# A change to a kernel

A Trainium2 kernel in raw Bass. Each change is traced through the code before it is run; then its result is given, and at the end why.

## The inputs

From the reference program:

~~~python
kernel_name = 'mk_adj_resnorm_d2_adj_r2_546a28'
_drawn_inputs = setup_inputs
def setup_inputs(seed: int=0):
    np.random.seed(seed)
    _w = jnp.asarray
    def _rec_inputs():
        import jax
        import jax.numpy as jnp
        _gk = jax.random.key(seed)
        x = -0.0004776 + 1.001 * jax.random.normal(jax.random.fold_in(_gk, 1), (1354, 512), jnp.float32)
        _a = jax.random.bernoulli(jax.random.fold_in(_gk, 2), 0.00295421, (1354, 1354))
        _a = jnp.logical_or(_a, jnp.eye(1354, dtype=bool))
        _af = _a.astype(jnp.float32)
        adj = _af
        return (x, adj)
    x, adj = _rec_inputs()
    def _L0_gnn_setup():
        import jax, jax.numpy as jnp
        import numpy as np
        N, H, E, HEADS = (1500, 512, 10000, 8)
        DK = H // HEADS
        key = jax.random.key(seed)
        k1, k2, k3, k4 = jax.random.split(key, 4)
        inst_feature = jax.random.normal(k1, (N, H), dtype=jnp.float32)
        rel_pair_index = jax.random.randint(k2, (E, 2), 0, N, dtype=jnp.int64)
        agg = jnp.zeros((N, N), dtype=jnp.float32)
        agg = agg.at[rel_pair_index[:, 0], rel_pair_index[:, 1]].set(1.0)
        agg = agg.at[jnp.arange(N), jnp.arange(N)].set(1.0)
        std = float(np.sqrt(2.0 / (H + DK)))
        Wq = jax.random.normal(k3, (H, H), dtype=jnp.float32) * std
        Wk = jax.random.normal(k4, (H, H), dtype=jnp.float32) * std
        bq = jnp.zeros((H,), dtype=jnp.float32)
        bk = jnp.zeros((H,), dtype=jnp.float32)
        return {'inst_feature': inst_feature, 'aggregator_matrix': agg, 'rel_pair_index': rel_pair_index, 'Wq': Wq, 'bq': bq, 'Wk': Wk, 'bk': bk}
    _L0_gnn_all = _L0_gnn_setup()
    _L0_gnn_in = {k: v for k, v in _L0_gnn_all.items() if k in ('rel_pair_index', 'Wq', 'bq', 'Wk', 'bk')}
    del _L0_gnn_all
    def _L1_gnn_setup():
        import jax, jax.numpy as jnp
        import numpy as np
        N = 4096
        IN_FEATURES = 512
        OUT_FEATURES = 512
        key = jax.random.key(seed)
        k_x, k_adj, k_w, k_b = jax.random.split(key, 4)
        x = jax.random.normal(k_x, (N, IN_FEATURES), dtype=jnp.float32)
        adj = jax.random.uniform(k_adj, (N, N), dtype=jnp.float32)
        stdv = 1.0 / np.sqrt(OUT_FEATURES)
        weight = jax.random.uniform(k_w, (IN_FEATURES, OUT_FEATURES), dtype=jnp.float32, minval=-stdv, maxval=stdv)
        bias = jax.random.uniform(k_b, (OUT_FEATURES,), dtype=jnp.float32, minval=-stdv, maxval=stdv)
        return {'x': x, 'adj': adj, 'weight': weight, 'bias': bias}
    _L1_gnn_all = _L1_gnn_setup()
    _L1_gnn_in = {k: v for k, v in _L1_gnn_all.items() if k in ('weight', 'bias')}
    del _L1_gnn_all
    return {'x': x, 'adj': adj, 'L0_gnn_rel_pair_index': _L0_gnn_in['rel_pair_index'], 'L0_gnn_Wq': _L0_gnn_in['Wq'], 'L0_gnn_bq': _L0_gnn_in['bq'], 'L0_gnn_Wk': _L0_gnn_in['Wk'], 'L0_gnn_bk': _L0_gnn_in['bk'], 'L1_gnn_weight': _L1_gnn_in['weight'], 'L1_gnn_bias': _L1_gnn_in['bias']}
def setup_inputs(seed=0):
    import zlib
    import numpy as np
    out = dict(_drawn_inputs(seed))
    spreads = {'L0_gnn_bq': (0.0, 2.0), 'L0_gnn_bk': (0.0, 2.0)}
    factors = {'L0_gnn_Wq': 40.394, 'L0_gnn_Wk': 46.139, 'L1_gnn_bias': 3.95}
    for name, (base, spread) in spreads.items():
        noise = np.random.default_rng([zlib.crc32(name.encode()), seed]).standard_normal(out[name].shape)
        drawn = base * np.exp(spread * noise) if base else spread * noise
        out[name] = jnp.asarray(drawn.astype(out[name].dtype))
    for name, factor in factors.items():
        out[name] = (out[name] * factor).astype(out[name].dtype)
    return out
~~~

## The kernel

This version passes the check below. Parts that the changes do not touch are left out, as marked.

~~~python
import numpy as np
import concourse.bass as bass
from concourse import mybir
from contextlib import ExitStack
N = 1354
H = 512
E = 10000
HEADS = 8
DK = H // HEADS
P = 128
T = (N + P - 1) // P
LAST = N - (T - 1) * P
EVEN = LAST // 16 * 16
FIRST_BLOCKS = 5
NP = T * P
KF = H // P
EP = 125
EC = E // EP
SLOTS = 64
TOP = 8
LOOKED = 44
LEFT = EC - LOOKED
EB = 4
LOOKS = (LEFT + EB - 1) // EB
HOT_PARTS = 3
WORDS_BEFORE = {2: (2,), 3: (3, 4), 4: (5, 6), 5: (7, 8), 6: (9, 10)}
FOLDS_AFTER = {0: (2,), 2: (3, 4), 3: (5, 6), 4: (7, 8), 5: (9, 10)}
COEFS_AFTER = {1: (2, 3), 2: (3, 5), 3: (5, 7), 4: (7, 9), 5: (9, 11)}
MIDDLE = 6
LOOKS_WITHIN = {T - 4: (0, 1), T - 3: (2, 3), T - 2: (4, 5), T - 1: (6, 7)}
LOOKS_IN_MIX = {2: 8}
SELECTS_IN_SUMS = 6
SELECTS_IN_MIX = {5: (6, 7)}
LOOKED_FIRST = LOOKED - 4
BIAS_ROW = SLOTS - 1
EARLY = 3
SPANS = [(0, 512), (512, 1024), (1024, N)]
UNITS = KF * len(SPANS)
HALF = H // 2
BIASES = 2 * KF
OUTS = 6
STAGES = 3
RING = 8
YS = 4
GW = H + 2
XS = 64.0
WS = 256.0
TINY = float(np.float32(1e-7))
A0 = float(np.float32(np.exp(-1e-7)))
EPS = 1e-5
FAR = 4096.0
GONE = -1e30
def resnorm_graph(nc, x, adj, pairs, pairs_left, bq, bk, w1, b1, adj_t, wq_t, wk_t, adj_diag, out):
    f32, f16, i32 = mybir.dt.float32, mybir.dt.float16, mybir.dt.int32
    i16, u8 = mybir.dt.int16, mybir.dt.uint8
    ALU, ACT, AX = mybir.AluOpType, mybir.ActivationFunctionType, mybir.AxisListType
    width = [P] * (T - 1) + [LAST]
    with ExitStack() as ctx:
        def sb(name, shape, dt=f32):
            return ctx.enter_context(nc.sbuf_tensor(name, shape, dt))
        def sem(name):
            return ctx.enter_context(nc.semaphore(name))
        row_dram = nc.dram_tensor("row_dram", [LEFT * EP], f16, kind="Internal").ap()
        col_dram = nc.dram_tensor("col_dram", [LEFT * EP], u8, kind="Internal").ap()
        x1_dram = nc.dram_tensor("x1_dram", [N, H], f32, kind="Internal").ap()
        sums_dram = nc.dram_tensor("sums_dram", [NP, GW], f32, kind="Internal").ap()
        adjT_dram = nc.dram_tensor("adjT_dram", [NP, NP], f16, kind="Internal").ap()
        live_map = nc.dram_tensor("live_map", [N, N], f32, kind="Internal").ap()
        live_flat = live_map.rearrange("i (j o) -> (i j) o", o=1)
        adj_flat = adj.rearrange("i (j o) -> (i j) o", o=1)
# ... lines 71 to 73 left out
        adjT = sb("adjT", [P, T, NP], f16)
        stage = sb("stage", [P, STAGES, NP])
        flat_stage = stage[:, :, :].rearrange("p r n -> p (r n)")
        w1_raw = flat_stage[:, 0:KF * H].rearrange("p (k o) -> p k o", k=KF)
        counts = sb("counts", [P, T, 2])
        wraw = sb("wraw", [P, 3 * KF * H])
        wT = sb("wT", [P, 2, KF, H])
# ... lines 81 to 89 left out
        stackL = sb("stackL", [P, NP], f16)
# ... lines 91 to 102 left out
        earlier = sb("earlier", [P, SLOTS])
# ... lines 104 to 116 left out
        ed_idx = sb("ed_idx", [P, EC], i32)
# ... lines 118 to 136 left out
        seen = sb("seen", [P, TOP])
        total = sb("total", [P, 1])
        pos = sb("pos", [P, 3, TOP])
        pos16 = sb("pos16", [P, TOP], f16)
        pos_all = ed_cand[0:EP]
        slot = sb("slot", [P, 16])
        slot_i = sb("slot_i", [P, 2], i32)
        cols_i = sb("cols_i", [P, 1], i32)
        new_row_i = sb("new_row_i", [P, 1], i32)
        beyond = sb("beyond", [P, 1])
        count_i = sb("count_i", [P, 1], i32)
        raw = wraw[:, :]
        at = 0
        def take(n):
            nonlocal at
            at += n
            return raw[:, at - n:at]
        EXTRA = SLOTS + 3
        xsub, xobj, spread, same, keq, vsame, small = map(take, (H, H, H, P, SLOTS, P, 80))
# ... lines 156 to 176 left out
        tr = [ctx.enter_context(nc.psum_tensor(f"tr{i}", [P, 512], f32)) for i in range(3)]
        tr16 = [b[:, :].bitcast(f16) for b in tr]
        acc = [ctx.enter_context(nc.psum_tensor(f"acc{i}", [P, 512], f32)) for i in range(5)]
        WORD, PRE, TOT, MANY, CMP = 0, EC, EC + TOP, EC + 2 * TOP, EC + 2 * TOP + 4
        edges_loaded, left_loaded, w1_loaded, wq_loaded, wk_loaded, bias_loaded = map(sem, ("edges_loaded", "left_loaded", "w1_loaded", "wq_loaded", "wk_loaded", "bias_loaded"))
        x_loaded = [sem(f"x_loaded{i}") for i in range(T)]
        adj_loaded = [sem(f"adj_loaded{i}") for i in range(RING)]
        diag_loaded, counts_stored, idx_ready, edges_looked_up = map(sem, ("diag_loaded", "counts_stored", "idx_ready", "edges_looked_up"))
        last_looked_up = sem("last_looked_up")
        row_stored, col_stored, row_spread, col_spread = map(sem, ("row_stored", "col_stored", "row_spread", "col_spread"))
        adjT_stored = [sem(f"adjT_stored{i}") for i in range(2)]
        y_stored = [sem(f"y_stored{i}") for i in range(YS)]
        pad_zeroed, consts, slot_consts, late_consts, bit_eye_ready = map(sem, ("pad_zeroed", "consts", "slot_consts", "late_consts", "bit_eye_ready"))
        dve_step, pool_step, edges_split = map(sem, ("dve_step", "pool_step", "edges_split"))
        x_hi, x_lo, w1_hi, w1_lo = map(sem, ("x_hi", "x_lo", "w1_hi", "w1_lo"))
        adj_cast, words_done, words_folded, table_ready = map(sem, ("adj_cast", "words_done", "words_folded", "table_ready"))
# ... lines 193 to 200 left out
        spread_ready, subs_spread, same_ready = map(sem, ("spread_ready", "subs_spread", "same_ready"))
        xsub_T, xobj_T, xsT_ready, xoT_ready, q_done, k_done = map(sem, ("xsub_T", "xobj_T", "xsT_ready", "xoT_ready", "q_done", "k_done"))
        cols_in, scores_ready, scores_spread = map(sem, ("cols_in", "scores_ready", "scores_spread"))
        live_done, exps_in, exps_done, shares_ready, mixed = map(sem, ("live_done", "exps_in", "exps_done", "shares_ready", "mixed"))
        qk_read, change_ready, change_T, dT_hi, dT_lo = map(sem, ("qk_read", "change_ready", "change_T", "dT_hi", "dT_lo"))
        dS_done, right_hi, right_lo = map(sem, ("dS_done", "right_hi", "right_lo"))
        cols_idx_ready, beyond_ready, x1_stored, new_rows_ready, new_rows_in = map(sem, ("cols_idx_ready", "beyond_ready", "x1_stored", "new_rows_ready", "new_rows_in"))
        bias_row_loaded, bias_split, biased, ones_laid, based, out_done, z_ready, z_moments, z_root = map(sem, ("bias_row_loaded", "bias_split", "biased", "ones_laid", "based", "out_done", "z_ready", "z_moments", "z_root"))
        z_stats, z_normed, z_half_normed = map(sem, ("z_stats", "z_normed", "z_half_normed"))
        map_clear, map_idx_ready, map_zeroed, map_marked = map(sem, ("map_clear", "map_idx_ready", "map_zeroed", "map_marked"))
# ... lines 211 to 214 left out
        def adj_room(t):
            n = t % RING
            if n < STAGES:
                return stage[:, n, :]
            if n < 2 * STAGES:
                return wraw[:, (n - STAGES) * NP:(n - STAGES + 1) * NP]
            return wT[:, :, :, :].rearrange("p n k o -> p (n k o)")[:, (n - 2 * STAGES) * NP:(n - 2 * STAGES + 1) * NP]
        def rows(ap2d, t):
            return ap2d[t * P:t * P + width[t], :]
        KEYS = 1
        KEY_TURNS = 5
        ROWS = KEYS + T * KEY_TURNS
        HEAD_TURNS = 4
        TAIL = 5 + HEADS * HEAD_TURNS
        ROW_TURNS = TAIL + 9
        HALVES = ROWS + T * ROW_TURNS
        MIX = HALVES + 1
        MIX_TURNS = 2
        FINISHED = MIX + KF * MIX_TURNS
        ROW_STEPS = 8 + HEADS * 11 + 3 + 3
        def overflow(eng):
            eng.wait_ge(count_ready, 1)
            return eng.If(eng.value_load(count_i[0:1, 0:1], min_val=0, max_val=E) > SLOTS)
        def general_sp(sp):
            sp.wait_ge(turn, KEYS)
            for t in range(T):
                sp.dma_start(x32[0:width[t], t, :], rows(x, t)).then_inc(general_in, 16)
            sp.wait_ge(map_clear, 1)
            for t in range(T):
                sp.dma_start(rows(live_map, t), d_adj[0:width[t]]).then_inc(map_zeroed, 16)
            sp.wait_ge(map_marked, 16 * EC)
            for t in range(T):
                sp.wait_ge(turn, ROWS + t * ROW_TURNS)
                sp.dma_start(d_adj[0:width[t]], rows(adj, t)).then_inc(rows_in, 16)
                sp.dma_start(d_live[0:width[t]], rows(live_map, t)).then_inc(rows_in, 16)
            sp.wait_ge(turn, FINISHED)
        def general_pool(pool):
            pool.wait_ge(map_idx_ready, 1)
            pool.wait_ge(map_zeroed, 16 * T)
            for c in range(EC):
                nc.gpsimd.indirect_dma_start(
                    out=live_flat, out_offset=bass.IndirectOffsetOnAxis(ap=ed_idx[0:EP, c:c + 1], axis=0),
                    in_=ones[0:EP, 0:1], in_offset=None, bounds_check=N * N - 1, oob_is_err=False).then_inc(map_marked, 16)
                pool.wait_ge(map_marked, 16 * (c + 1))
            pool.wait_ge(turn, FINISHED)
# ... lines 260 to 314 left out
        def general_act(act):
            A = nc.scalar
# ... lines 317 to 346 left out
        def general_dve(dve):
            V = nc.vector
# ... lines 349 to 351 left out
            def step(ins):
                nonlocal k
                k += 1
                ins.then_inc(general_step, 1)
                dve.wait_ge(general_step, base + k)
            dve.wait_ge(based, EARLY)
            dve.wait_ge(late_consts, 4)
            for t in range(T):
                dve.wait_ge(x_loaded[t], 32 if t < T - 1 else 64)
            dve.wait_ge(counts_stored, 16)
            for b in range(YS):
                dve.wait_ge(y_stored[b], 16 * len(range(b, T, YS)))
            step(V.tensor_scalar(pos_all, ed_ok[0:EP], -float(N * N), float(N * N), ALU.mult, ALU.add))
            step(V.tensor_tensor(pos_all, pos_all, ed_lin[0:EP], ALU.add))
            V.tensor_copy(ed_idx[0:EP], pos_all).then_inc(map_idx_ready, 1)
            V.memset(d_adj, 0.0).then_inc(map_clear, 1)
            V.memset(d_live, 0.0).then_inc(turn, 1)
# ... lines 369 to 448 left out
        def out_bank(t):
            return (acc[3], tr[1], acc[2], acc[4], acc[0], acc[1])[t % OUTS]
        def last_bank(half):
            return (out_bank(T - 1), tr[0])[half]
        def sum_bank(i):
            return (acc[0], acc[1], tr[2])[i % 3]
        def mix_bank(u):
            return acc[(2, 4, 0, 1)[u % 4]]
        def y4(t):
            return (y if t % 4 < 2 else xd)[:, t % 2, :]
        def edge_slice(n):
            return slice(n * EB * EP, min((n + 1) * EB, LEFT) * EP)
        @block.sync
        def _(sp):
            sp.dma_start(ed_i[0:EP], pairs.rearrange("(p c) two -> p c two", p=EP)).then_inc(edges_loaded, 16)
            def load_adj(t):
                if t >= RING:
                    sp.wait_ge(adj_cast, t - RING + 1)
                if t == 0:
                    sp.dma_start(adj_room(t)[:, 0:FIRST_BLOCKS * P], adj_t[t][:, 0:FIRST_BLOCKS * P]).then_inc(first_loaded, 16)
                    load_x(0)
                    sp.dma_start(adj_room(t)[:, FIRST_BLOCKS * P:NP], adj_t[t][:, FIRST_BLOCKS * P:NP]).then_inc(adj_loaded[t % RING], 16)
                    return
                sp.dma_start(adj_room(t), adj_t[t]).then_inc(adj_loaded[t % RING], 16)
            def load_x(t):
                if t < T - 1:
                    sp.dma_start(x_sb[:, t, :], rows(x, t)).then_inc(x_loaded[t], 16)
                    return
                sp.wait_ge(pad_zeroed, 1)
                for a, b in ((0, EVEN), (EVEN, LAST)):
                    sp.dma_start(x_sb[a:b, t, :], x[t * P + a:t * P + b, :]).then_inc(x_loaded[t], 16)
            load_adj(0)
            for t in range(1, 3):
                load_x(t)
            sp.dma_start(left_i, pairs_left).then_inc(left_loaded, 16)
            load_adj(1)
            for t in range(3, T):
                load_x(t)
            for t in range(2, T):
                load_adj(t)
            sp.dma_start(bias_row[:, :], b1.rearrange("(o h) -> o h", o=1)).then_inc(bias_row_loaded, 16)
            for n, b in enumerate((bq, bk)):
                for k in range(KF):
                    sp.dma_start(bias_col[:, n, k:k + 1], b[k * P:(k + 1) * P].rearrange("(p o) -> p o", o=1)).then_inc(bias_loaded, 16)
            sp.wait_ge(adj_cast, T)
            sp.dma_start(w1_raw, w1.rearrange("(k p) o -> p k o", p=P)).then_inc(w1_loaded, 16)
            sp.wait_ge(edges_looked_up, 16 * LOOKED_FIRST)
            for k in range(T):
                if k >= 2:
                    sp.wait_ge(adjT_stored[k % 2], 16 * (k // 2))
                sp.dma_start(adjT_dram[k * P:(k + 1) * P, :], adjT[:, k, :]).then_inc(adjT_stored[k % 2], 16)
            sp.dma_start(wT[:, 0], wq_t.rearrange("(k p) o -> p k o", p=P)).then_inc(wq_loaded, 16)
            sp.dma_start(wT[:, 1], wk_t.rearrange("(k p) o -> p k o", p=P)).then_inc(wk_loaded, 16)
            sp.wait_ge(bias_split, 2)
            for half in range(2):
                bias_at = 64 * half + BIAS_ROW
                sp.dma_start(stackR[bias_at:bias_at + 1, 1, :], bias_hl[:, half, :]).then_inc(biased, 16)
            sp.wait_ge(x1_lo, T)
            sp.wait_ge(new_rows_in, 16)
            for t in range(T - 1):
                sp.dma_start(x_sb[:, t, :], rows(x1_dram, t)).then_inc(x_loaded[t], 16)
# ... lines 510 to 523 left out
        def _(pool):
# ... lines 525 to 533 left out
            for k in range(T):
                nc.gpsimd.memset(power[:, k:k + 1], float(2 ** k)).then_inc(consts, 1)
            nc.gpsimd.memset(bit_eye[:, :, P:P + 1], 1.0).then_inc(consts, 1)
            nc.gpsimd.iota(row_no[:], pattern=[[P, T]], base=0, channel_multiplier=1,
                           allow_small_or_imprecise_dtypes=True).then_inc(consts, 1)
            nc.gpsimd.affine_select(out=ident[:], in_=ident[:], compare_op=ALU.not_equal, fill=1.0,
                                    base=0, pattern=[[-1, P]], channel_multiplier=1).then_inc(slot_consts, 1)
            nc.gpsimd.affine_select(out=below16[:], in_=ones16[:], compare_op=ALU.is_gt, fill=0.0,
                                    base=0, pattern=[[1, P]], channel_multiplier=-1).then_inc(slot_consts, 1)
            nc.gpsimd.iota(slot_of[:].rearrange("p (a b) -> p a b", a=2), pattern=[[0, 2], [1, SLOTS]], base=0, channel_multiplier=0,
                           allow_small_or_imprecise_dtypes=True).then_inc(slot_consts, 1)
            nc.gpsimd.memset(beyond[:], 0.0).then_inc(beyond_ready, 1)
            for half in range(2):
                pool.wait_ge(beyond_ready, 1 + half)
                nc.gpsimd.affine_select(out=beyond[:], in_=beyond[:], compare_op=ALU.not_equal, fill=FAR,
                                        base=-(64 * half + BIAS_ROW), pattern=[[0, 1]], channel_multiplier=1).then_inc(beyond_ready, 1)
            pool.wait_ge(idx_ready, 1)
            for c in range(LOOKED):
                nc.gpsimd.indirect_dma_start(
                    out=ed_adj[0:EP, c:c + 1], out_offset=None, in_=adj_flat,
                    in_offset=bass.IndirectOffsetOnAxis(ap=ed_idx[0:EP, c:c + 1], axis=0)).then_inc(edges_looked_up if c < LOOKED_FIRST else last_looked_up, 16)
            nc.gpsimd.memset(earlier[:], 1.0).then_inc(late_consts, 1)
            pool.wait_ge(edges_looked_up, 16 * LOOKED_FIRST)
            pool.wait_ge(last_looked_up, 16 * (LOOKED - LOOKED_FIRST))
            for half in range(2):
                pool.wait_ge(late_consts, 1 + half)
                part = earlier[64 * half:64 * half + 64, :]
                nc.gpsimd.affine_select(out=part, in_=part, compare_op=ALU.is_gt, fill=0.0,
                                        base=0, pattern=[[-1, SLOTS]], channel_multiplier=1).then_inc(late_consts, 1)
            pool.wait_ge(late_consts, 3)
            nc.gpsimd.iota(col_no[:], pattern=[[1, NP]], base=0, channel_multiplier=0,
                           allow_small_or_imprecise_dtypes=True).then_inc(late_consts, 1)
# ... lines 566 to 575 left out
            nc.gpsimd.indirect_dma_start(
                out=xsub, out_offset=None, in_=x,
                in_offset=bass.IndirectOffsetOnAxis(ap=slot_i[:, 0:1], axis=0)).then_inc(xsub_in, 16)
            pool.wait_ge(counts_stored, 16)
            for b in range(YS):
                pool.wait_ge(y_stored[b], 16 * len(range(b, T, YS)))
            nc.gpsimd.indirect_dma_start(
                out=gsub, out_offset=None, in_=sums_dram,
                in_offset=bass.IndirectOffsetOnAxis(ap=slot_i[:, 0:1], axis=0)).then_inc(gsub_in, 16)
            pool.wait_ge(ones_laid, 1)
            pool.wait_ge(cols_idx_ready, 1)
            for b in range(2):
                pool.wait_ge(adjT_stored[b], 16 * len(range(b, T, 2)))
            nc.gpsimd.indirect_dma_start(
                out=stackL[:, :], out_offset=None, in_=adjT_dram,
                in_offset=bass.IndirectOffsetOnAxis(ap=cols_i[:, 0:1], axis=0), bounds_check=NP - 1, oob_is_err=False).then_inc(cols_in, 16)
            pool.wait_ge(x1_stored, 16 * T)
            pool.wait_ge(new_rows_ready, 2)
            nc.gpsimd.indirect_dma_start(
                out=x1_dram, out_offset=bass.IndirectOffsetOnAxis(ap=new_row_i[0:BIAS_ROW, 0:1], axis=0),
                in_=q[0:BIAS_ROW], in_offset=None, bounds_check=N - 1, oob_is_err=False).then_inc(new_rows_in, 16)
            for rows_in in (xsub_in, xobj_in, cols_in, gsub_in, new_rows_in):
                pool.wait_ge(rows_in, 16)
            with overflow(pool):
                general_pool(pool)
        @block.scalar
        def _(act):
            def cast_adj(t):
                blocks = adj_room(t).rearrange("p (k i) -> p k i", k=T)
                if t == 0:
                    act.wait_ge(first_loaded, 16)
                    nc.scalar.copy(adjT[:, 0:FIRST_BLOCKS, 0:P], blocks[:, 0:FIRST_BLOCKS]).then_inc(first_cast, 1)
                    high_x(0)
                    act.wait_ge(adj_loaded[0], 16)
                    nc.scalar.copy(adjT[:, FIRST_BLOCKS:T, 0:P], blocks[:, FIRST_BLOCKS:T]).then_inc(adj_cast, 1)
                else:
                    act.wait_ge(adj_loaded[t % RING], 16 * (t // RING + 1))
                    nc.scalar.copy(adjT[:, :, t * P:(t + 1) * P], blocks).then_inc(adj_cast, 1)
            def root(s, floor):
                return nc.scalar.activation(s[:, 10:11], s[:, 7:8], ACT.Sqrt, bias=floor)
            def high_x(t):
                act.wait_ge(x_loaded[t], 16 if t < T - 1 else 32)
                nc.scalar.mul(xs[:, 0, t, :], x_sb[:, t, :], XS).then_inc(x_hi, 1)
            act.dma_start(aii_all, adj_diag).then_inc(diag_loaded, 16)
            act.wait_ge(consts, 1)
            nc.scalar.activation(table_loader[:, 0:1], eps[:], ACT.Sqrt)
            act.wait_ge(consts, 2)
            for k in range(T):
                nc.scalar.mul(bit_eye[:, k, 0:P], ident16[:], float(2 ** k)).then_inc(bit_eye_ready, 1)
            cast_adj(0)
            for t in range(1, 3):
                high_x(t)
            cast_adj(1)
            for t in range(3, T):
                high_x(t)
# ... lines 631 to 655 left out
            def mix_high(u):
                i, j = SPANS[u // KF]
                act.wait_ge(mix_done, u + 1)
                nc.scalar.mul(mix[:, 0, u % KF, i:j], mix_bank(u)[:, 0:j - i], 1.0 / XS).then_inc(mix_hi, 1)
# ... lines 660 to 706 left out
        def _(dve):
            steps = 0
            def step(ins):
                nonlocal steps
                steps += 1
                ins.then_inc(dve_step, 1)
                dve.wait_ge(dve_step, steps)
            V = nc.vector
# ... lines 715 to 726 left out
            def edge_keys():
                step(V.tensor_tensor(eok, e[:, :, 0], e[:, :, 1], ALU.not_equal))
                step(V.tensor_tensor(eok, eok, ein, ALU.mult))
                step(V.scalar_tensor_tensor(ed_key[0:EP], e[:, :, 0], 2048.0, e[:, :, 1], ALU.mult, ALU.add))
                step(V.scalar_tensor_tensor(ed_key[0:EP], ed_key[0:EP], 1.0, eok, ALU.add, ALU.mult))
            def split_left():
                dve.wait_ge(left_loaded, 16)
                step(V.tensor_copy(left, left_i))
                step(V.tensor_scalar(left_n.bitcast(f32), left, 0.0, float(N), ALU.is_lt, ALU.mult))
                step(V.tensor_tensor(left, left, left_n.bitcast(f32), ALU.add))
                step(V.tensor_copy(left_n, left))
                step(V.tensor_scalar(left_n, left_n, P - 1, None, ALU.bitwise_and))
                V.tensor_copy(row16[:], left_n[:, :, 0]).then_inc(edges_split, 1)
                V.tensor_copy(col8[:], left_n[:, :, 1]).then_inc(edges_split, 1)
            def edge_bits():
                whole, block_no = ed_n[0:EP, LOOKED:EC], ed_block[0:EP, LOOKED:EC]
                step(V.tensor_copy(whole, e[:, LOOKED:EC, 1]))
                step(V.tensor_scalar(block_no, whole, 7, 15, ALU.logical_shift_right, ALU.bitwise_and))
                step(V.tensor_scalar(block_no, block_no, 127, 1 << 23, ALU.add, ALU.mult))
                step(V.tensor_copy(ed_bit[0:EP, LOOKED:EC], block_no.bitcast(f32)))
            def split_x(t):
                dve.wait_ge(x_hi, t + 1)
                V.scalar_tensor_tensor(xs[:, 1, t, :], x_sb[:, t, :], XS, xs[:, 0, t, :],
                                       ALU.mult, ALU.subtract).then_inc(x_lo, 1)
            def fold(i):
                bank, new = tr[i % 2], fold_in[:, i % 2, :]
                dve.wait_ge(words_done, i + 1)
                V.scalar_tensor_tensor(counts[:, i, 0:1], bank[:, P:P + 1], XS, two_c0[:, i:i + 1], ALU.mult, ALU.add).then_inc(dve_step, 1)
                (V.scalar_tensor_tensor(folded[:] if i == 0 else new, ident16[:], diag_bit[:, i:i + 1], bank[:, 0:P], ALU.mult, ALU.add)
                 ).then_inc(words_folded, 1)
                if i:
                    dve.wait_ge(words_folded, i + 1)
                    V.tensor_tensor(folded[:], folded[:], new, ALU.bitwise_or).then_inc(dve_step, 1)
                nonlocal steps
                steps += 2 if i else 1
            def coefs(first, last):
                dve.wait_ge(dve_step, steps)
                col = slice(first, last)
                step(V.reciprocal(gain[:, col], counts[:, col, 0]))
                step(V.tensor_tensor(inv[:, col], gain[:, col], neg_c0[:, col], ALU.mult))
                step(V.tensor_scalar(inv[:, col], inv[:, col], 1.0, None, ALU.add))
                V.scalar_tensor_tensor(eps_row[:, col], inv[:, col], EPS, inv[:, col], ALU.mult, ALU.mult).then_inc(coefs_ready, last - first)
            def moments(s, v):
                step(V.bn_stats(s[:, 0:6], v))
                return V.bn_aggr(s[:, 6:8], s[:, 0:6])
            def scale_shift(s):
                step(V.reciprocal(s[:, 8:9], s[:, 10:11]))
                return V.tensor_scalar(s[:, 9:10], s[:, 6:7], -1.0, s[:, 8:9], ALU.mult, ALU.mult)
            def hot_part(n):
                a, b = LEFT * EP * n // HOT_PARTS, LEFT * EP * (n + 1) // HOT_PARTS
                dve.wait_ge(row_spread, 16)
                V.tensor_scalar(hot[:, a:b], hot[:, a:b], row_no[:, 0:1], None, ALU.is_equal).then_inc(hot_ready, 1)
            def pick(n):
                dve.wait_ge(looked, n + 1)
                dve.wait_ge(col_spread, 16)
                part, bank = edge_slice(n), tr[n % 2]
                V.scalar_tensor_tensor(hot[:, part], cols[:, part], row_no[:, 0:1], bank[:, 0:part.stop - part.start],
                                       ALU.is_equal, ALU.mult).then_inc(picked, 1)
            def mix_low(u):
                i, j = SPANS[u // KF]
                dve.wait_ge(mix_hi, u + 1)
                V.scalar_tensor_tensor(mix[:, 1, u % KF, i:j], mix_bank(u)[:, 0:j - i], 1.0 / XS, mix[:, 0, u % KF, i:j],
                                       ALU.mult, ALU.subtract).then_inc(mix_lo, 1)
# ... lines 790 to 795 left out
            step(V.tensor_scalar(neg_c0, aii_all, XS, -XS / A0, ALU.mult, ALU.add))
            step(V.tensor_scalar(two_c0, neg_c0, -2.0, None, ALU.mult))
            step(V.scalar_tensor_tensor(diag_bit, aii_all, -1.0, power, ALU.mult, ALU.mult))
            split_left()
            for t in range(3, 9):
                split_x(t)
            fold(0)
            for t in range(9, T):
                split_x(t)
            coefs(0, 1)
            fold(1)
            coefs(1, 2)
            edge_bits()
            edge_keys()
            def add_sums(i):
                dve.wait_ge(sums_done, i + 1)
                dve.wait_ge(coefs_ready, i + 1)
                if i >= YS:
                    dve.wait_ge(x1_ready, i - YS + 1)
                    dve.wait_ge(y_stored[i % YS], 16 * (i // YS))
                V.scalar_tensor_tensor(y4(i), sum_bank(i)[:, :], gain[:, i:i + 1], x_sb[:, i, :],
                                       ALU.mult, ALU.add).then_inc(y_ready, 1)
                dve.wait_ge(y_ready, i + 1)
                if i >= 2:
                    dve.wait_ge(x1_ready, i - 1)
                moments(st[:, i % 2], y4(i)).then_inc(moments_ready, 1)
            def scale_shift_of(i):
                dve.wait_ge(root_ready, i + 1)
                scale_shift(st[:, i % 2]).then_inc(stats_ready, 1)
            def low_x1(i):
                dve.wait_ge(x1_hi, i + 1)
                V.scalar_tensor_tensor(x1s[:, 1, i, :], x_sb[:, i, :], XS, x1s[:, 0, i, :],
                                       ALU.mult, ALU.subtract).then_inc(x1_lo, 1)
# ... lines 829 to 855 left out
            step(V.tensor_copy(word, acc[3][0:EP, WORD:WORD + LEFT]))
            step(V.tensor_tensor(word, word, bit, ALU.bitwise_and))
            step(V.scalar_tensor_tensor(cand[:, LOOKED:EC], word, 0.0, ekey[:, LOOKED:EC], ALU.is_gt, ALU.mult))
            dve.wait_ge(edges_looked_up, 16 * LOOKED_FIRST)
            dve.wait_ge(last_looked_up, 16 * (LOOKED - LOOKED_FIRST))
            step(V.scalar_tensor_tensor(cand[:, 0:LOOKED], ed_adj[0:EP], 1.0, ekey[:, 0:LOOKED], ALU.is_equal, ALU.mult))
            step(V.max(best, cand))
            step(V.tensor_copy(ti[:, 0], best))
# ... lines 864 to 893 left out
            dve.wait_ge(compacted, 1)
            step(V.tensor_copy(slot[:, 0:3], acc[3][:, CMP:CMP + 3]))
            V.tensor_copy(slot_i[:], slot[:, 0:2]).then_inc(slot_idx_ready, 1)
            dve.wait_ge(beyond_ready, 3)
            V.tensor_tensor(cols_i[:], slot[:, 0:1], beyond[:], ALU.add).then_inc(cols_idx_ready, 1)
            step(V.scalar_tensor_tensor(total[:], acc[3][:, MANY:MANY + 1], 2.0 * SLOTS, seen[:, TOP - 1:TOP], ALU.mult, ALU.add))
            V.tensor_scalar(count_i[:], total[:], float(E), None, ALU.min).then_inc(count_ready, 1)
            step(V.tensor_scalar(fits, total[:], float(SLOTS), None, ALU.is_le))
            sub, key, valid = slot[:, 3:4], slot[:, 4:5], slot[:, 2:3]
            step(V.tensor_scalar(slot[:, 5:6], valid, -1.0, FAR, ALU.add, ALU.mult))
            step(V.tensor_tensor(sub, slot[:, 0:1], slot[:, 5:6], ALU.add))
# ... lines 905 to 1026 left out
            def finish_stats(t):
                dve.wait_ge(z_root, t + 1)
                scale_shift(st[:, t % 2]).then_inc(z_stats, 1)
# ... lines 1030 to 1062 left out
        def _(pe):
            mm = nc.tensor.matmul
            def keep_warm(n):
                for _ in range(n):
                    mm(tr[2][:, 0:P], ones16[:], ones16[:], start=True, stop=True)
            def words(t):
                pe.wait_ge(adj_cast, t + 1)
                if t >= 2:
                    pe.wait_ge(words_folded, t - 1)
                for k in range(T):
                    last = mm(tr[t % 2][:, 0:P + 1], adjT[:, k, t * P:(t + 1) * P], bit_eye[:, k, :], start=(k == 0), stop=(k == T - 1))
                last.then_inc(words_done, 1)
            def sum_neighbours(i, ks):
                for k in ks:
                    if i == 0:
                        pe.wait_ge(x_lo, k + 1)
                    for half in range(2):
                        last = mm(sum_bank(i)[:, :], adjT[0:width[k], k, i * P:(i + 1) * P], xs[0:width[k], half, k, :],
                                  start=(k == 0 and half == 0), stop=(k == T - 1 and half == 1))
                    if k == T - 1:
                        last.then_inc(sums_done, 1)
            def look(n):
                part = edge_slice(n)
                if n == 0:
                    pe.wait_ge(words_folded, T)
                    pe.wait_ge(table_ready, 1)
                pe.wait_ge(hot_ready, -(-part.stop * HOT_PARTS // (LEFT * EP)))
                if n >= 2:
                    pe.wait_ge(picked, n - 1)
                mm(tr[n % 2][:, 0:part.stop - part.start], table[:], hot[:, part], start=True, stop=True).then_inc(looked, 1)
            def select(n):
                pe.wait_ge(picked, n + 1)
                for c in range(n * EB, min((n + 1) * EB, LEFT)):
                    last = mm(acc[3][0:EP, WORD + c:WORD + c + 1], hot[:, c * EP:(c + 1) * EP], ones16[:, 0:1], start=True, stop=True)
                if n == LOOKS - 1:
                    last.then_inc(selected, 1)
# ... lines 1099 to 1174 left out
            def project(bank, n, rows_T):
                for o in range(KF):
                    for k in range(KF):
                        last = mm(bank[:, o * SLOTS:(o + 1) * SLOTS], wT[:, n, k, o * P:(o + 1) * P],
                                  rows_T[:, k * SLOTS:(k + 1) * SLOTS], start=(k == 0), stop=(k == KF - 1))
                return last
# ... lines 1181 to 1211 left out
            mix_rows(126, UNITS * T)
            def base(bank, t, columns):
                for k in range(KF):
                    for n, (a, b) in enumerate(((0, 0), (0, 1), (1, 0))):
                        last = mm(bank, mix[:, a, k, t * P:(t + 1) * P], whl[:, b, k, columns], start=(k == 0 and n == 0), stop=False)
                return last
            def correct(bank, t, columns):
                if t == 0:
                    pe.wait_ge(cols_in, 16)
                    pe.wait_ge(right_hi, 2)
                    pe.wait_ge(right_lo, 1)
                    pe.wait_ge(biased, 32)
                mm(bank, stackL[:, t * P:(t + 1) * P], stackR[:, 1, columns], start=False, stop=True).then_inc(out_done, 1)
            everything = slice(0, H)
            for t in range(EARLY):
                pe.wait_ge(mix_lo, (4, 4, 9)[t])
                base(out_bank(t)[:, :], t, everything).then_inc(based, 1)
            with overflow(pe):
                general_pe(pe, base)
# ... lines 1231 to 1240 left out
                columns = slice(half * HALF, (half + 1) * HALF)
                base(last_bank(half)[:, 0:HALF], T - 1, columns)
                correct(last_bank(half)[:, 0:HALF], T - 1, columns)
_INS = ['x', 'adj', 'L0_gnn_rel_pair_index', 'pairs_left', 'L0_gnn_bq', 'L0_gnn_bk', 'L1_gnn_weight', 'L1_gnn_bias', 'adj_T', 'L0_gnn_Wq_T', 'L0_gnn_Wk_T', 'adj_diag']
def lay_out(inputs):
    laid = dict(inputs)
    adj = np.asarray(inputs["adj"])
    padded = np.zeros((NP, NP), adj.dtype)
    padded[:N, :N] = adj
    laid["adj_T"] = padded.reshape(T, P, T, P).transpose(0, 3, 2, 1).reshape(T, P, NP)
    pairs = np.asarray(inputs["L0_gnn_rel_pair_index"])
    laid["pairs_left"] = pairs.reshape(EP, EC, 2)[:, LOOKED:].transpose(1, 0, 2)
    laid["adj_diag"] = np.diagonal(padded).reshape(T, P).T
    for name in ("L0_gnn_Wq", "L0_gnn_Wk"):
        laid[name + "_T"] = np.asarray(inputs[name]).T
    return laid
def kernel(**inputs):
# ... lines 1258 to 1264 left out
    for name in _INS:
        a = _np.ascontiguousarray(inputs[name])
        arrays[f"in_{name}"] = a
        args.append(nc.dram_tensor(f"in_{name}", a.shape, _mybir.dt.from_np(a.dtype), kind="ExternalInput").ap())
    args.append(nc.dram_tensor("out_0", (N, H), _mybir.dt.float32, kind="ExternalOutput").ap())
# ... lines 1270 to 1273 left out
~~~

## The check

Each version is built for the chip and then run in the instruction-level simulator with its race detector on. The run must end, and the outputs must be finite and agree with the reference within bounds. A version can fail by a data race, a semaphore race, a deadlock, NaN or inf, wrong values, a read of memory that it has not written, or a refusal by the build. The simulator fills memory that was never written with NaN and refuses most reads of bytes that still belong to an earlier tile. The race detector takes semaphore waits and drains, with what follows from them, as order. Queue order serves between TensorE's matmuls and transposes, except in the row-tile case below; on another engine it does not order a compute instruction's write after an earlier compute instruction's read, whatever the distance. It also counts as data races, when nothing orders them, two engines on one PSUM bank and 32-partition quadrant, reads included; two matmuls from different row tiles of one tiling mode into one bank and quadrant; and two Pool instructions in which different Q7 cores both read or both write the same 16 partitions, the cores being counted from each operand's start partition. A wait on an engine's compute instruction covers its earlier compute instructions. Most reads of SBUF or PSUM bytes last written under another tensor's name are refused, padding included.

## Change 1, to the kernel above

~~~diff
--- before.py
+++ after.py
@@ -31,7 +31,6 @@
 LOOKS_IN_MIX = {2: 8}
 SELECTS_IN_SUMS = 6
 SELECTS_IN_MIX = {5: (6, 7)}
-LOOKED_FIRST = LOOKED - 4
 BIAS_ROW = SLOTS - 1
 EARLY = 3
 SPANS = [(0, 512), (512, 1024), (1024, N)]
@@ -50,7 +49,7 @@
 EPS = 1e-5
 FAR = 4096.0
 GONE = -1e30
-def resnorm_graph(nc, x, adj, pairs, pairs_left, bq, bk, w1, b1, adj_t, wq_t, wk_t, adj_diag, out):
+def resnorm_graph(nc, x, adj, pairs, pairs_left, bq, bk, w1, b1, adj_t, wq_t, wk_t, adj_diag, adj_t_rows, out):
     f32, f16, i32 = mybir.dt.float32, mybir.dt.float16, mybir.dt.int32
     i16, u8 = mybir.dt.int16, mybir.dt.uint8
     ALU, ACT, AX = mybir.AluOpType, mybir.ActivationFunctionType, mybir.AxisListType
@@ -64,7 +63,6 @@
         col_dram = nc.dram_tensor("col_dram", [LEFT * EP], u8, kind="Internal").ap()
         x1_dram = nc.dram_tensor("x1_dram", [N, H], f32, kind="Internal").ap()
         sums_dram = nc.dram_tensor("sums_dram", [NP, GW], f32, kind="Internal").ap()
-        adjT_dram = nc.dram_tensor("adjT_dram", [NP, NP], f16, kind="Internal").ap()
         live_map = nc.dram_tensor("live_map", [N, N], f32, kind="Internal").ap()
         live_flat = live_map.rearrange("i (j o) -> (i j) o", o=1)
         adj_flat = adj.rearrange("i (j o) -> (i j) o", o=1)
@@ -74,6 +72,7 @@
         adjT = sb("adjT", [P, T, NP], f16)
         stage = sb("stage", [P, STAGES, NP])
         flat_stage = stage[:, :, :].rearrange("p r n -> p (r n)")
+        slot_cols = stage[:, STAGES - 1, :]
         w1_raw = flat_stage[:, 0:KF * H].rearrange("p (k o) -> p k o", k=KF)
         counts = sb("counts", [P, T, 2])
         wraw = sb("wraw", [P, 3 * KF * H])
@@ -141,9 +140,7 @@
         pos_all = ed_cand[0:EP]
         slot = sb("slot", [P, 16])
         slot_i = sb("slot_i", [P, 2], i32)
-        cols_i = sb("cols_i", [P, 1], i32)
         new_row_i = sb("new_row_i", [P, 1], i32)
-        beyond = sb("beyond", [P, 1])
         count_i = sb("count_i", [P, 1], i32)
         raw = wraw[:, :]
         at = 0
@@ -182,9 +179,7 @@
         x_loaded = [sem(f"x_loaded{i}") for i in range(T)]
         adj_loaded = [sem(f"adj_loaded{i}") for i in range(RING)]
         diag_loaded, counts_stored, idx_ready, edges_looked_up = map(sem, ("diag_loaded", "counts_stored", "idx_ready", "edges_looked_up"))
-        last_looked_up = sem("last_looked_up")
         row_stored, col_stored, row_spread, col_spread = map(sem, ("row_stored", "col_stored", "row_spread", "col_spread"))
-        adjT_stored = [sem(f"adjT_stored{i}") for i in range(2)]
         y_stored = [sem(f"y_stored{i}") for i in range(YS)]
         pad_zeroed, consts, slot_consts, late_consts, bit_eye_ready = map(sem, ("pad_zeroed", "consts", "slot_consts", "late_consts", "bit_eye_ready"))
         dve_step, pool_step, edges_split = map(sem, ("dve_step", "pool_step", "edges_split"))
@@ -201,10 +196,11 @@
         spread_ready, subs_spread, same_ready = map(sem, ("spread_ready", "subs_spread", "same_ready"))
         xsub_T, xobj_T, xsT_ready, xoT_ready, q_done, k_done = map(sem, ("xsub_T", "xobj_T", "xsT_ready", "xoT_ready", "q_done", "k_done"))
         cols_in, scores_ready, scores_spread = map(sem, ("cols_in", "scores_ready", "scores_spread"))
+        cols_laid = sem("cols_laid")
         live_done, exps_in, exps_done, shares_ready, mixed = map(sem, ("live_done", "exps_in", "exps_done", "shares_ready", "mixed"))
         qk_read, change_ready, change_T, dT_hi, dT_lo = map(sem, ("qk_read", "change_ready", "change_T", "dT_hi", "dT_lo"))
         dS_done, right_hi, right_lo = map(sem, ("dS_done", "right_hi", "right_lo"))
-        cols_idx_ready, beyond_ready, x1_stored, new_rows_ready, new_rows_in = map(sem, ("cols_idx_ready", "beyond_ready", "x1_stored", "new_rows_ready", "new_rows_in"))
+        x1_stored, new_rows_ready, new_rows_in = map(sem, ("x1_stored", "new_rows_ready", "new_rows_in"))
         bias_row_loaded, bias_split, biased, ones_laid, based, out_done, z_ready, z_moments, z_root = map(sem, ("bias_row_loaded", "bias_split", "biased", "ones_laid", "based", "out_done", "z_ready", "z_moments", "z_root"))
         z_stats, z_normed, z_half_normed = map(sem, ("z_stats", "z_normed", "z_half_normed"))
         map_clear, map_idx_ready, map_zeroed, map_marked = map(sem, ("map_clear", "map_idx_ready", "map_zeroed", "map_marked"))
@@ -355,6 +351,7 @@
                 ins.then_inc(general_step, 1)
                 dve.wait_ge(general_step, base + k)
             dve.wait_ge(based, EARLY)
+            dve.wait_ge(cols_laid, 2)
             dve.wait_ge(late_consts, 4)
             for t in range(T):
                 dve.wait_ge(x_loaded[t], 32 if t < T - 1 else 64)
@@ -467,6 +464,7 @@
                 if t == 0:
                     sp.dma_start(adj_room(t)[:, 0:FIRST_BLOCKS * P], adj_t[t][:, 0:FIRST_BLOCKS * P]).then_inc(first_loaded, 16)
                     load_x(0)
+                    load_x(1)
                     sp.dma_start(adj_room(t)[:, FIRST_BLOCKS * P:NP], adj_t[t][:, FIRST_BLOCKS * P:NP]).then_inc(adj_loaded[t % RING], 16)
                     return
                 sp.dma_start(adj_room(t), adj_t[t]).then_inc(adj_loaded[t % RING], 16)
@@ -478,8 +476,7 @@
                 for a, b in ((0, EVEN), (EVEN, LAST)):
                     sp.dma_start(x_sb[a:b, t, :], x[t * P + a:t * P + b, :]).then_inc(x_loaded[t], 16)
             load_adj(0)
-            for t in range(1, 3):
-                load_x(t)
+            load_x(2)
             sp.dma_start(left_i, pairs_left).then_inc(left_loaded, 16)
             load_adj(1)
             for t in range(3, T):
@@ -492,11 +489,6 @@
                     sp.dma_start(bias_col[:, n, k:k + 1], b[k * P:(k + 1) * P].rearrange("(p o) -> p o", o=1)).then_inc(bias_loaded, 16)
             sp.wait_ge(adj_cast, T)
             sp.dma_start(w1_raw, w1.rearrange("(k p) o -> p k o", p=P)).then_inc(w1_loaded, 16)
-            sp.wait_ge(edges_looked_up, 16 * LOOKED_FIRST)
-            for k in range(T):
-                if k >= 2:
-                    sp.wait_ge(adjT_stored[k % 2], 16 * (k // 2))
-                sp.dma_start(adjT_dram[k * P:(k + 1) * P, :], adjT[:, k, :]).then_inc(adjT_stored[k % 2], 16)
             sp.dma_start(wT[:, 0], wq_t.rearrange("(k p) o -> p k o", p=P)).then_inc(wq_loaded, 16)
             sp.dma_start(wT[:, 1], wk_t.rearrange("(k p) o -> p k o", p=P)).then_inc(wk_loaded, 16)
             sp.wait_ge(bias_split, 2)
@@ -542,19 +534,13 @@
                                     base=0, pattern=[[1, P]], channel_multiplier=-1).then_inc(slot_consts, 1)
             nc.gpsimd.iota(slot_of[:].rearrange("p (a b) -> p a b", a=2), pattern=[[0, 2], [1, SLOTS]], base=0, channel_multiplier=0,
                            allow_small_or_imprecise_dtypes=True).then_inc(slot_consts, 1)
-            nc.gpsimd.memset(beyond[:], 0.0).then_inc(beyond_ready, 1)
-            for half in range(2):
-                pool.wait_ge(beyond_ready, 1 + half)
-                nc.gpsimd.affine_select(out=beyond[:], in_=beyond[:], compare_op=ALU.not_equal, fill=FAR,
-                                        base=-(64 * half + BIAS_ROW), pattern=[[0, 1]], channel_multiplier=1).then_inc(beyond_ready, 1)
             pool.wait_ge(idx_ready, 1)
             for c in range(LOOKED):
                 nc.gpsimd.indirect_dma_start(
                     out=ed_adj[0:EP, c:c + 1], out_offset=None, in_=adj_flat,
-                    in_offset=bass.IndirectOffsetOnAxis(ap=ed_idx[0:EP, c:c + 1], axis=0)).then_inc(edges_looked_up if c < LOOKED_FIRST else last_looked_up, 16)
+                    in_offset=bass.IndirectOffsetOnAxis(ap=ed_idx[0:EP, c:c + 1], axis=0)).then_inc(edges_looked_up, 16)
             nc.gpsimd.memset(earlier[:], 1.0).then_inc(late_consts, 1)
-            pool.wait_ge(edges_looked_up, 16 * LOOKED_FIRST)
-            pool.wait_ge(last_looked_up, 16 * (LOOKED - LOOKED_FIRST))
+            pool.wait_ge(edges_looked_up, 16 * LOOKED)
             for half in range(2):
                 pool.wait_ge(late_consts, 1 + half)
                 part = earlier[64 * half:64 * half + 64, :]
@@ -583,12 +569,14 @@
                 out=gsub, out_offset=None, in_=sums_dram,
                 in_offset=bass.IndirectOffsetOnAxis(ap=slot_i[:, 0:1], axis=0)).then_inc(gsub_in, 16)
             pool.wait_ge(ones_laid, 1)
-            pool.wait_ge(cols_idx_ready, 1)
-            for b in range(2):
-                pool.wait_ge(adjT_stored[b], 16 * len(range(b, T, 2)))
+            pool.wait_ge(adj_cast, T)
             nc.gpsimd.indirect_dma_start(
-                out=stackL[:, :], out_offset=None, in_=adjT_dram,
-                in_offset=bass.IndirectOffsetOnAxis(ap=cols_i[:, 0:1], axis=0), bounds_check=NP - 1, oob_is_err=False).then_inc(cols_in, 16)
+                out=slot_cols, out_offset=None, in_=adj_t_rows,
+                in_offset=bass.IndirectOffsetOnAxis(ap=slot_i[:, 0:1], axis=0)).then_inc(cols_in, 16)
+            pool.wait_ge(cols_in, 16)
+            for half in range(2):
+                slots = slice(64 * half, 64 * half + BIAS_ROW)
+                nc.gpsimd.tensor_copy(stackL[slots, :], slot_cols[slots]).then_inc(cols_laid, 1)
             pool.wait_ge(x1_stored, 16 * T)
             pool.wait_ge(new_rows_ready, 2)
             nc.gpsimd.indirect_dma_start(
@@ -606,6 +594,7 @@
                     act.wait_ge(first_loaded, 16)
                     nc.scalar.copy(adjT[:, 0:FIRST_BLOCKS, 0:P], blocks[:, 0:FIRST_BLOCKS]).then_inc(first_cast, 1)
                     high_x(0)
+                    high_x(1)
                     act.wait_ge(adj_loaded[0], 16)
                     nc.scalar.copy(adjT[:, FIRST_BLOCKS:T, 0:P], blocks[:, FIRST_BLOCKS:T]).then_inc(adj_cast, 1)
                 else:
@@ -623,8 +612,7 @@
             for k in range(T):
                 nc.scalar.mul(bit_eye[:, k, 0:P], ident16[:], float(2 ** k)).then_inc(bit_eye_ready, 1)
             cast_adj(0)
-            for t in range(1, 3):
-                high_x(t)
+            high_x(2)
             cast_adj(1)
             for t in range(3, T):
                 high_x(t)
@@ -796,12 +784,12 @@
             step(V.tensor_scalar(neg_c0, aii_all, XS, -XS / A0, ALU.mult, ALU.add))
             step(V.tensor_scalar(two_c0, neg_c0, -2.0, None, ALU.mult))
             step(V.scalar_tensor_tensor(diag_bit, aii_all, -1.0, power, ALU.mult, ALU.mult))
+            for t in range(3, 8):
+                split_x(t)
             split_left()
-            for t in range(3, 9):
+            for t in range(8, T):
                 split_x(t)
             fold(0)
-            for t in range(9, T):
-                split_x(t)
             coefs(0, 1)
             fold(1)
             coefs(1, 2)
@@ -856,8 +844,7 @@
             step(V.tensor_copy(word, acc[3][0:EP, WORD:WORD + LEFT]))
             step(V.tensor_tensor(word, word, bit, ALU.bitwise_and))
             step(V.scalar_tensor_tensor(cand[:, LOOKED:EC], word, 0.0, ekey[:, LOOKED:EC], ALU.is_gt, ALU.mult))
-            dve.wait_ge(edges_looked_up, 16 * LOOKED_FIRST)
-            dve.wait_ge(last_looked_up, 16 * (LOOKED - LOOKED_FIRST))
+            dve.wait_ge(edges_looked_up, 16 * LOOKED)
             step(V.scalar_tensor_tensor(cand[:, 0:LOOKED], ed_adj[0:EP], 1.0, ekey[:, 0:LOOKED], ALU.is_equal, ALU.mult))
             step(V.max(best, cand))
             step(V.tensor_copy(ti[:, 0], best))
@@ -894,8 +881,6 @@
             dve.wait_ge(compacted, 1)
             step(V.tensor_copy(slot[:, 0:3], acc[3][:, CMP:CMP + 3]))
             V.tensor_copy(slot_i[:], slot[:, 0:2]).then_inc(slot_idx_ready, 1)
-            dve.wait_ge(beyond_ready, 3)
-            V.tensor_tensor(cols_i[:], slot[:, 0:1], beyond[:], ALU.add).then_inc(cols_idx_ready, 1)
             step(V.scalar_tensor_tensor(total[:], acc[3][:, MANY:MANY + 1], 2.0 * SLOTS, seen[:, TOP - 1:TOP], ALU.mult, ALU.add))
             V.tensor_scalar(count_i[:], total[:], float(E), None, ALU.min).then_inc(count_ready, 1)
             step(V.tensor_scalar(fits, total[:], float(SLOTS), None, ALU.is_le))
@@ -1217,7 +1202,7 @@
                 return last
             def correct(bank, t, columns):
                 if t == 0:
-                    pe.wait_ge(cols_in, 16)
+                    pe.wait_ge(cols_laid, 2)
                     pe.wait_ge(right_hi, 2)
                     pe.wait_ge(right_lo, 1)
                     pe.wait_ge(biased, 32)
@@ -1241,13 +1226,14 @@
                 columns = slice(half * HALF, (half + 1) * HALF)
                 base(last_bank(half)[:, 0:HALF], T - 1, columns)
                 correct(last_bank(half)[:, 0:HALF], T - 1, columns)
-_INS = ['x', 'adj', 'L0_gnn_rel_pair_index', 'pairs_left', 'L0_gnn_bq', 'L0_gnn_bk', 'L1_gnn_weight', 'L1_gnn_bias', 'adj_T', 'L0_gnn_Wq_T', 'L0_gnn_Wk_T', 'adj_diag']
+_INS = ['x', 'adj', 'L0_gnn_rel_pair_index', 'pairs_left', 'L0_gnn_bq', 'L0_gnn_bk', 'L1_gnn_weight', 'L1_gnn_bias', 'adj_T', 'L0_gnn_Wq_T', 'L0_gnn_Wk_T', 'adj_diag', 'adj_T_rows']
 def lay_out(inputs):
     laid = dict(inputs)
     adj = np.asarray(inputs["adj"])
     padded = np.zeros((NP, NP), adj.dtype)
     padded[:N, :N] = adj
     laid["adj_T"] = padded.reshape(T, P, T, P).transpose(0, 3, 2, 1).reshape(T, P, NP)
+    laid["adj_T_rows"] = padded.T[:N]
     pairs = np.asarray(inputs["L0_gnn_rel_pair_index"])
     laid["pairs_left"] = pairs.reshape(EP, EC, 2)[:, LOOKED:].transpose(1, 0, 2)
     laid["adj_diag"] = np.diagonal(padded).reshape(T, P).T
~~~

### Trace

1. Hunks in order.
 - `LOOKED_FIRST` is deleted.
 - `resnorm_graph` gains `adj_t_rows`; `adjT_dram` is removed.
 - `slot_cols = stage[:, STAGES - 1, :]` is new; `cols_i` and `beyond` go.
 - Semaphores `last_looked_up`, `adjT_stored`, `cols_idx_ready` and `beyond_ready` go; `cols_laid` arrives.
 - `general_dve` waits `cols_laid` 2.
 - SP issues `load_x(1)` inside `load_adj(0)` and loses the eleven `adjT_dram` stores with their waits.
 - Pool loses the `beyond` block and puts all 44 lookups on `edges_looked_up`. It gathers float32 rows into `slot_cols`, then copies 63 partitions twice into `stackL`.
 - ACT runs `high_x(1)` earlier.
 - DVE reorders `split_x`, `split_left` and `fold(0)`, waits `edges_looked_up` 704 and drops the `cols_i` add.
 - PE waits `cols_laid` 2 in `correct`.
 - `_INS` and `lay_out` gain `adj_T_rows`.

2. Does the new source hold the same numbers? T = 11, NP = 1408. `laid["adj_T"][t][p][k][i]` is `padded[t*128+i, k*128+p]`, and the cast puts it at `adjT[p, k, t*128+i]`. The old store made `adjT_dram[j, c] = padded[c, j]`. The new `padded.T[:N]` gives row j, column c = `padded[c, j]`, shape [1354, 1408]. The contents match. The casts are exact for 0 and 1. The last name in `_INS` is `adj_T_rows`, and `out` is appended after it, which matches the signature.

3. Can an index leave the 1354 rows now that `bounds_check` is gone? The index operand is `slot_i[:, 0:1]`, all 128 partitions. The existing gather of `xsub` uses the same operand over `x`, also 1354 rows, with no bounds check. Any index outside would already fail there, so the new gather is inside too.

4. Are the bias rows 63 and 127 of `stackL` preserved? The old form added 4096 at those partitions, so the bounds check dropped them. The new form copies `slice(0, 63)` and `slice(64, 127)`, so partitions 63 and 127 are untouched. `pool.wait_ge(ones_laid, 1)` stands before both copies, as it stood before the old gather. The laying of the ones is in an omitted line, but its order against the writes of `stackL` is the same as before.

5. Who else uses the bytes of `slot_cols`? It is float elements 2816..4223 of `flat_stage`. `adj_room` gives them to t = 2 and t = 10. The load of t = 10 is waited on by ACT through `adj_loaded[2]` at 32, ACT then casts and increments `adj_cast` to 11, and Pool has `pool.wait_ge(adj_cast, T)`. That orders both the load and the read of it before the gather. `w1_raw` takes elements 0..2047 of the same tensor, below 2816, so there is no overlap. Other views of `stage` may stand in omitted lines; the printed ones are disjoint. The name `stage` is the same for writer and reader.

6. Is the gather complete before the copy? The only increment of `cols_in` is this DMA's 16, and `pool.wait_ge(cols_in, 16)` follows it. The DMA page of the Trainium skill says the full 16 means all data landed. The later wait in the `rows_in` loop is still satisfied. Source and destination of the gather are both float32, so there is no DMA cast.

7. Are the two Pool copies legal and free of a Q7 conflict? Both operands are in SBUF, float32 to float16, starting at partition 0 or 64 in both input and output. The first touches partitions 0..62, the second 64..126. No group of 16 partitions is shared, whichever core is assigned to it, so there is no cross-core write or read. The earlier Pool or DVE write of the ones is behind `ones_laid`.

8. Does PE see both copies? Each copy adds 1 to `cols_laid`. `pe.wait_ge(cols_laid, 2)` needs both, and only these two increments exist in the print. PE reads all 128 partitions of `stackL`; rows 63 and 127 come from the laying of ones, which reached PE through Pool's wait on `ones_laid` before the copies.

9. Can the overflow branch collide with `slot_cols`? `general_dve` now waits `cols_laid` 2 before `V.memset(d_adj...)`, and SP's general loads wait `turn`, raised by DVE afterwards. Pool issues the copies before its `with overflow(pool)`, so the DVE wait is met. No circle arises there: the copies wait on `ones_laid`, `adj_cast` and `cols_in` and stand behind Pool's earlier waits, and none of these needs anything from the branch. The remaining body of the branch is left out.

10. Does SP lose an order it needed? It lost `edges_looked_up` and the `adjT_stored` waits. The next DMAs write `wT[:, 0]` and `wT[:, 1]`, whose earlier users are ring rooms 6 and 7, t = 6 and 7. `sp.wait_ge(adj_cast, T)` remains above and covers both casts. The `stackR` bias rows still follow `bias_split` 2. Nothing in the print writes `adjT` after its casts, so the absence of the stores exposes nothing.

11. Lookup semaphore: 44 DMAs add 16 each, 704 in all. Pool and DVE both wait for `16 * LOOKED` = 704, the full sum. No partial wait remains, so no different subset of increments can meet one.

12. Removed `beyond` block: did its waits cover something else? Pool's waits on `beyond_ready` and DVE's wait of 3 covered earlier constants. Later Pool work on constants shown is `earlier`, guarded by `late_consts`, and `col_no` after `late_consts` 3. The in-place update of `ident` stood ahead of the block and drew nothing from it. DVE's wait came after `compacted`. PE's compaction matmuls and the constants they need are in omitted lines; the printed consumers do not rest on `beyond_ready`.

13. Start order on SP and ACT. SP: first part of block 0, x 0, x 1, rest of block 0, x 2. ACT: `first_loaded`, first cast, `high_x(0)`, `high_x(1)`, `adj_loaded[0]` 16, second cast, `high_x(2)`. `x_hi` still rises in order of t: 1, 2, 3. SP has no wait between those loads, so ACT is never left waiting.

14. DVE reordering. `split_x` runs 3..7, then `split_left`, then 8..10, then `fold(0)`. `x_lo` still rises in order, as `pe.wait_ge(x_lo, k + 1)` needs. `split_x(10)` needs `x_hi` 11; ACT reaches `high_x(10)` after `cast_adj(1)`, and SP loads x 10 before adj blocks 2 onward. Neither waits on a fold. Does PE block? Inside `words`, t = 0 and 1 wait only on `adj_cast`; `words(2)` also waits on `words_folded` 1, given by `fold(0)`, which waits `words_done` 1. No cycle. The count `steps` stays right: `split_x` does not touch `dve_step`, and `fold(0)` adds 1 just before `coefs(0, 1)` waits for it. `edges_split` now comes later, but ACT's printed prefix up to `high_x(10)` does not wait on it, nor does SP.

15. Weighing. No fault is met on the printed lines. The riskiest new access is the gather into `slot_cols`, since `stage` room 2 is reused; `pool.wait_ge(adj_cast, T)` closes it for the ring, and the bound 2048 < 2816 closes it for `w1_raw`. The remaining doubt is an unseen alias of `stage` or an unseen consumer of the removed order; a data race would be the form of such a fault. The forecast is that the version passes.

Verdict before the run: it passes the check (chance of passing: 85 in 100).

### Result

The version failed with a data race.

~~~text
RaceCondition: Serialization hazard (Pool instruction with Q7 core 0 reading SBUF partitions 64-79 then Pool instruction with Q7 core 4 reading SBUF partitions 64-79): the earlier instruction is Pool instruction #90 and engine Pool is only synchronized with Pool instructions through #76 when the current instruction issues; two Q7 cores both reading, or both writing, the same 16 SBUF partitions at the same time can corrupt data and hang the Pool engine (seen on trn2 hardware). Make the Pool engine wait for the earlier instruction's completion before it issues the current one.
Earlier instruction:
I-430 :  PL TensorCopy out=[dt.float16@stackL_set+90112:[[1408, 63], [1, 1408]]] in=[dt.float32@stage_set+273152:[[4224, 63], [1, 1408]]]  update:S[cols_laid]++1
Current instruction:
I-435 :  PL DMACopy out=[dt.float32@x1_dram_set:[[512, 1354], [1, 512]]] in=[dt.float32@wraw_set+2452:[[6144, 63], [1, 512]], dt.int32@new_row_i_set:[[1, 63], [1, 1]], R[Pool_val_1353_433]] queue=qPoolDynamic mode=Copy oob_is_err=False cce_op=AluOpType.bypass single_packet=False ant_dge_precooked=False  update:S[new_rows_in]+=16
~~~

## Trying a fix

The message pairs Pool's #90 (I-430), the second copy into `stackL`, with the scatter into `x1_dram` (I-435). The copy has `half` = 1, so `slots` is 64..126. Cores are counted from the operand's start, so core 0 reads partitions 64-79. The message gives core 4 that group in the scatter, although the scatter's printed operands name 63 partitions from 0. Pool is synchronized only through #76. Its waits on `x1_stored` and `new_rows_ready` do not establish the copy's completion, and only DVE and PE wait on `cols_laid`. The change added the copy; step 7 compared the copies only with each other. Pool must wait for both increments before the scatter. A wait right after the loop also covers the gathers and scatters of the overflow branch.

~~~diff
--- before.py
+++ after.py
@@ -578,4 +578,5 @@
                 slots = slice(64 * half, 64 * half + BIAS_ROW)
                 nc.gpsimd.tensor_copy(stackL[slots, :], slot_cols[slots]).then_inc(cols_laid, 1)
+            pool.wait_ge(cols_laid, 2)
             pool.wait_ge(x1_stored, 16 * T)
             pool.wait_ge(new_rows_ready, 2)
~~~

`cols_laid` reaches 2 only when both copies are complete, so the scatter can no longer issue beside core 0's read of partitions 64-79. Both increments precede the wait on Pool and depend on nothing after it, so no circle or changed count arises. The scatter already follows the copies in program order. The remaining risk is a second fault that the first one hid, likely in a left-out use of `stage` or `stackL`; it weighs little. Chance of passing: 88 in 100.

The patched version passed the check.

The run confirms that waiting for both copies on Pool removes the reported race and that the check finds no other; the patched version was not run on a chip. The patch cures the fault and gives up only the scatter's overlap with the copies. The try says step 7 compared the copies "only with each other", but that step also put the laying of the ones "behind `ones_laid`". Its "gathers" of the overflow branch are not in `general_pool`, which issues only scatters, `out=live_flat`.

## Why change 1 failed

The GPSIMD page of the Trainium skill says that consecutive Pool instructions are no barrier between Q7 cores, and the check counts cores from each start partition. Before the change no Pool copy was printed before the scatter, and `pool.wait_ge(late_consts, 3)` closed the start-64 work on `earlier`.

The overlap of cores is a real trn2 hazard; whether this DMA makes core 4 read that group on a chip is unclear.

The trace in hindsight. Step 7 went wrong. It found that no group of 16 partitions is shared, "whichever core is assigned to it", which holds for the pair of copies alone. Of the neighbours it looked only backwards, at the ones. It did not look forward to the next Pool instruction.

The printed code shows a start of 64 in `slice(64 * half, 64 * half + BIAS_ROW)`, then two waits that name other work, and the scatter, which also stands in the passing kernel. The patched version adds the missing wait there.

Step 9 used Pool's issue order before the branch only to show that the DVE wait is met, which holds; that issue order does not order one Q7 core against another. Step 15 ranked the gather into `slot_cols` as riskiest, and its finding of no fault on the printed lines and its forecast of a pass fell with step 7. The race it allowed for, through an unseen alias of `stage`, is not the one reported.

To carry over. When a change adds a Pool instruction, compare it with the Pool instructions before and after it, indirect DMAs included, and count the cores from each operand's start partition. Where different cores both read or both write the same 16 partitions, or one reads what another wrote, Pool must wait for the earlier instruction's completion before it issues the later one. Under this checker do not take a DMA's printed partition range as the limit of the cores it occupies.
